# A change to a kernel

A Trainium2 kernel in raw Bass. Each change is traced through the code before it is run; then its result is given, and at the end why.

## The inputs

The reference program's inputs, by name, type and shape:

~~~text
x: float32 [16, 112, 256]
ctx_1024: float32 [16, 375, 256]
mask_1x1xSxS2_if1: int32 [1, 1, 112, 375]
mask_BxS2_bf1: bool [16, 375]
L0_attn_Wqkv: float32 [256, 768]
L0_attn_bqkv: float32 [768]
L0_attn_Wproj: float32 [256, 256]
L0_attn_bproj: float32 [256]
L0_attn_gamma: float32 []
L0_xattn_W_q: float32 [256, 256]
L0_xattn_W_k: float32 [256, 256]
L0_xattn_W_v: float32 [256, 256]
L0_xattn_W_o: float32 [256, 256]
L0_ffn_gate_w: float32 [256, 8]
L0_ffn_gate_b: float32 [8]
L0_ffn_w1: float32 [8, 256, 1024]
L0_ffn_b1: float32 [8, 1024]
L0_ffn_w2: float32 [8, 1024, 256]
L0_ffn_b2: float32 [8, 256]
L0_ffn_ws1: float32 [256, 1024]
L0_ffn_bs1: float32 [1024]
L0_ffn_ws2: float32 [1024, 256]
L0_ffn_bs2: float32 [256]
L1_attn_Wq: float32 [256, 256]
L1_attn_bq: float32 [256]
L1_attn_Wk: float32 [256, 256]
L1_attn_bk: float32 [256]
L1_attn_Wv: float32 [256, 256]
L1_attn_bv: float32 [256]
L1_attn_Wo: float32 [256, 256]
L1_attn_bo: float32 [256]
L1_attn_J_attn: float32 [16, 16, 16]
L1_attn_lambda_attn: float32 []
L1_xattn_W_q: float32 [256, 256]
L1_xattn_b_q: float32 [256]
L1_xattn_W_kv: float32 [256, 512]
L1_xattn_b_kv: float32 [512]
L1_xattn_W_o: float32 [256, 256]
L1_xattn_b_o: float32 [256]
L1_ffn_q_w: float32 [1024, 256]
L1_ffn_k_w: float32 [1024, 256]
L1_ffn_v_w: float32 [64, 256, 128]
L1_ffn_o_w: float32 [64, 128, 256]
L1_ffn_sel_v_w: float32 [64, 256]
L1_ffn_sel_o_w: float32 [64, 256]
L1_ffn_route_scale: float32 [1]
~~~

## The kernel

This version passes the check below. Parts that the changes do not touch are left out, as marked.

~~~python
from contextlib import ExitStack
import concourse.bass as bass
from concourse import mybir
F32 = mybir.dt.float32
F32R = mybir.dt.float32r
U8 = mybir.dt.uint8
I32 = mybir.dt.int32
BF16 = mybir.dt.bfloat16
ALU = mybir.AluOpType
ACT = mybir.ActivationFunctionType
AX = mybir.AxisListType
B, T, D = 16, 112, 256
TOK = B * T
P = 128
DC = D // P
S2 = 375
KT, KP = 3, 125
CB = 4
NC = B // CB
CT = CB * T
ST = 2 * P
H, HD = 16, 16
EPS = 1e-5
NEG = 4.0e9
ds = bass.ds
# ... lines 26 to 42 left out
    def sem(self, name):
        self.sems.append(self.nc.alloc_semaphore(f"{self.name}_{name}"))
        return self.sems[-1]
    def block(self):
        return self.stack.enter_context(self.nc.Block())
class Chain:
    def __init__(self, engine, sem, base=0):
        self.engine, self.sem, self.base, self.n = engine, sem, base, 0
    def link(self, instruction, passed=None):
        self.n += 1
        instruction.then_inc(self.sem, 1)
        if passed is None:
            self.engine.wait_ge(self.sem, self.base + self.n)
        else:
            wait_apart(self.engine, passed, (self.sem, self.base + self.n))
def wait(engine, sem, count):
    if not isinstance(count, int) or count > 0:
        engine.wait_ge(sem, count)
def wait_apart(engine, passed, *waits):
    for sem, count in waits:
        wait(engine, sem, count)
    if not all(isinstance(count, int) for sem, count in waits):
        engine.sem_inc(passed, 1)
def split_product(nc, out, w, x, first=True, last=True):
    nc.tensor.matmul(out, w[0], x[0], start=first, stop=False)
    nc.tensor.matmul(out, w[0], x[1], start=False, stop=False)
    return nc.tensor.matmul(out, w[1], x[0], start=False, stop=last)
def rows(ap, n):
    return ap.rearrange("(a n) -> a n", a=1).broadcast_to([n, ap.shape[0]])
def column(ap, m):
    return ap[m * P:(m + 1) * P].rearrange("(p a) -> p a", a=1)
def stage_load(nc, x_in, x, xt, ident, pairs, gate):
    with Stage(nc, "load") as s:
        ps = s.banks("ps", 4)
        loaded = [s.sem(f"loaded{c}") for c in range(NC)]
        pairs_loaded, ident_zero, ident_ready = s.sem("pairs_loaded"), s.sem("ident_zero"), s.sem("ident_ready")
        transposed, xt_ready = s.sem("transposed"), s.sem("xt_ready")
# ... lines 80 to 97 left out
        def _(pe):
            pe.wait_ge(ident_ready, 1)
            for c in range(NC):
                pe.wait_ge(loaded[c], 16)
                for d in range(DC):
                    n = c * DC + d
                    if n >= 4:
                        pe.wait_ge(xt_ready, n - 3)
# ... lines 106 to 110 left out
        def _(act):
            for n in range(NC * DC):
                c, d = n // DC, n % DC
                act.wait_ge(transposed, n + 1)
                nc.scalar.copy(xt[:, d, c * CT:(c + 1) * CT], ps[:, n % 4, 0:CT]).then_inc(xt_ready, 1)
def stage_decay_attention(nc, x, xt, ident, w, wp, qk_bias, v_bias, y_bias, gam, ahead):
    with Stage(nc, "decay") as s:
        power = s.sb("power", [T, T])
        mask = s.sb("mask", [T, T])
        half = s.sb("half", [T, CB])
        xs = s.sb("xs", [P, DC, CT])
        qk = s.sb("qk", [P, 4, CT])
        v = s.sb("v", [T, CB, D])
        sc = s.sb("sc", [T, CB, T])
        mx = s.sb("mx", [T, CB])
        e = s.sb("e", [T, CB, T])
        rs = s.sb("rs", [T, CB])
        ri = s.sb("ri", [T, CB])
        pr = s.sb("pr", [T, CB, T])
        pt = s.sb("pt", [T, CB, T])
        o = s.sb("o", [P, DC, CT])
        y = s.sb("y", [T, CB, D])
        st = s.sb("st", [T, CB, 6])
        mv = s.sb("mv", [T, CB, 2])
        var = s.sb("var", [T, CB])
        rstd = s.sb("rstd", [T, CB])
        xn = s.sb("xn", [T, CB, D])
        ps = s.banks("ps", 8)
        act_passed, dve_passed = s.sem("act_passed"), s.sem("dve_passed")
        mask_ready, pool_chain = s.sem("mask_ready"), s.sem("pool_chain")
        half_ready = s.sem("half_ready")
        xs_ready, qk_done, v_done, qk_ready = (s.sem(n) for n in ("xs_ready", "qk_done", "v_done", "qk_ready"))
        chain = s.sem("chain")
# ... lines 144 to 152 stand in the diff
                step(c, False, False)
            step(NC - 1, False, True)
        @block.sync
        def _(sp):
            for tile, source, sem in ahead:
                sp.dma_start(tile, source).then_inc(sem, 16)
        @block.gpsimd
        def _(pool):
            c = Chain(pool, pool_chain)
            pool.memset(half[:], -0.5).then_inc(half_ready, 1)
            c.link(pool.iota(power[:], pattern=[[-1, T]], base=0, channel_multiplier=1,
                             allow_small_or_imprecise_dtypes=True))
            c.link(pool.tensor_scalar_max(power[:], power[:], 0.0))
            c.link(pool.tensor_tensor(mask[:], gam[:].broadcast_to([T, T]), power[:], ALU.pow))
            pool.affine_select(out=mask[:], in_=mask[:], compare_op=ALU.is_ge, fill=0.0, base=0,
                               pattern=[[-1, T]], channel_multiplier=1).then_inc(mask_ready, 1)
            with pool.Fori(0, NC) as c:
                pool.wait_ge(var_ready, c + 1)
                pool.tensor_tensor(rstd[:], var[:], half[:], ALU.pow).then_inc(rstd_ready, 1)
                pool.wait_ge(xn_ready, c + 1)
# ... lines 173 to 186 stand in the diff
                    for k in range(DC):
                        last = nc.tensor.matmul(ps[0:T, 4 + j // 2, (j % 2) * D:(j % 2 + 1) * D],
                                                xs[:, k, j * T:(j + 1) * T], w[:, k, 2 * D:3 * D],
                                                start=k == 0, stop=k == DC - 1)
                last.then_inc(v_done, 1)
            def turn_out(c):
# ... lines 193 to 199 stand in the diff
                pe.wait_ge(qk_ready, 4 * c + 4)
                for j in range(CB):
                    for k in range(DC):
# ... lines 203 to 218 stand in the diff
                        last = nc.tensor.matmul(ps[:, d, j * T:(j + 1) * T], v[:, j, d * P:(d + 1) * P],
# ... lines 220 to 232 stand in the diff
        def _(act):
            def queries_keys(c):
                for m in range(4):
                    act.wait_ge(qk_done, 4 * c + m + 1)
                    if m == 0:
                        wait(act, s_done, c)
                    nc.scalar.activation(qk[:, m, :], ps[:, m, 0:CT], ACT.Identity,
                                         bias=qk_bias[:, m:m + 1]).then_inc(qk_ready, 1)
# ... lines 241 to 259 stand in the diff
            nc.scalar.copy(xs[:], xt[:, :, 0:CT]).then_inc(xs_ready, 1)
            queries_keys(0)
            over_chunks(act, step)
            store_turned(NC - 1)
        @block.vector
        def _(dve):
            def values(c, ch):
# ... lines 267 to 293 stand in the diff
                for j in range(CB):
# ... lines 295 to 309 stand in the diff
            over_chunks(dve, step)
def stage_cross_attention(nc, name, x, xt, ident, ctx, wraw, w_loaded, cx_raw, ctx_loaded, transposed, constants,
                          const_loaded, mask, mask_by_batch, ahead):
    with Stage(nc, name) as s:
        QW, KW, VW, OW = range(4)
        wt = [s.sb(f"w{n}", [P, DC, D]) for n in range(4)]
        w = [wt[n] if transposed[n] else wraw[:, n] for n in range(4)]
        biases = constants is not None
        qk_bias, v_bias, o_bias = constants or (s.sb("qk_bias", [P, 2, DC]), s.sb("v_bias", [P, D]), s.sb("o_bias", [T, D]))
        half = s.sb("half", [T, 1])
        cx = s.sb("cx", [P, DC, S2])
        PAIR = 2 * HD
        KEYS = S2 + S2 % 2
        ks = s.sb("ks", [P, 2 * DC, S2], F32R)
        qs = s.sb("qs", [P, 2 * DC, T], F32R)
        k_dram = [s.dram(f"k_dram{b}", [2 * D, S2]) for b in range(2)]
        q_dram = [s.dram(f"q_dram{b}", [2 * D, T]) for b in range(2)]
        kk = [s.sb(f"k{b}", [3 * PAIR, H // 2, KEYS], F32R) for b in range(2)]
        q = [s.sb(f"q{b}", [3 * PAIR, H // 2, 2, T], F32R) for b in range(2)]
# ... lines 329 to 331 left out
        NB = 8
        sc = s.sb("sc", [T, NB, S2])
        mn = [s.sb(f"mn{b}", [T, H]) for b in range(2)]
        pr = s.sb("pr", [T, NB, S2])
        rs = [s.sb(f"rs{b}", [T, H]) for b in range(2)]
        pt = s.sb("pt", [KP, NB, KT * T])
        osb = s.sb("osb", [P, 4 * T])
        ri = s.sb("ri", [T, H])
# ... lines 340 to 347 left out
        ps = s.banks("ps", 8)
        FRONT, SCORES, TURNED, OUT, TAIL = 0, 2, 4, 6, 7
        dve_passed, sp_passed, pool_passed = s.sem("dve_passed"), s.sem("sp_passed"), s.sem("pool_passed")
# ... lines 351 to 356 left out
        x_stored = s.sem("x_stored")
        s_done, s_max, exped, t_done = (s.sem(n) for n in ("s_done", "s_max", "exped", "t_done"))
# ... lines 359 to 361 left out
        xn_ready, xt_done, xt_ready, chain = (s.sem(n) for n in ("xn_ready", "xt_done", "xt_ready", "chain"))
        CHAIN = 5
# ... lines 364 to 374 left out
        def over_batches(engine, batch):
            batch(0, 0, "first")
            with engine.Fori(0, (B - 4) // 2) as i:
# ... lines 378 to 392 left out
        def wait_front_read(engine, g, u):
# ... lines 394 to 399 left out
            if u in (C0, C1):
                engine.wait_ge(f_act, act_count(g, u))
            else:
                engine.wait_ge(f_dve, dve_count(g, u))
        def wait_turned_read(engine, b, h):
# ... lines 405 to 408 left out
            engine.wait_ge(pt_act if h % 2 == 1 else pt_dve, b * (H // 2) + h // 2 + 1)
        @block.sync
        def _(sp):
            def load_context(b, parity):
                if not (isinstance(b, int) and b < 2):
                    wait_apart(sp, sp_passed, (f_done, done_count(b - 3, C1)))
                sp.dma_start(cx_raw[parity], ctx[ds(b, 1)].rearrange("a (k p) d -> p (a k) d", p=KP))\
                  .then_inc(ctx_loaded[parity], 16)
            def load_mask(b, parity):
                wait_apart(sp, sp_passed, (mask_ready, b - 1))
                sp.dma_start(mask_raw[parity][:], mask[ds(b, 1)].broadcast_to([T, S2]))\
# ... lines 420 to 429 left out
            def stack(b, parity):
                wait_apart(sp, sp_passed, (q_stored, (b + 1) * 16))
                wait_apart(sp, sp_passed, (s_done, (b - 1) * H))
# ... lines 433 to 445 left out
            if not mask_by_batch:
                sp.dma_start(mask_raw[0][:], mask).then_inc(mask_loaded[0], 16)
# ... lines 448 to 465 left out
            batch(0, 0, "first")
            with sp.Fori(0, (B - 6) // 2) as i:
# ... lines 468 to 476 left out
        def _(pool):
# ... lines 478 to 489 left out
            def convert_mask(b, parity):
                wait_apart(pool, pool_passed, (mask_loaded[parity], (b - parity) * 8 + 16), (s_max, (b - 1) * H))
                pool.tensor_scalar(masked[parity][:], mask_raw[parity][:], -1.0, NEG * 1e20, ALU.add, ALU.mult)\
# ... lines 493 to 495 left out
            def batch(b, parity, kind):
                if mask_by_batch and kind != "last":
                    convert_mask(b + 1, 1 - parity)
                if kind != "first":
                    normalise(b - 1)
            def normalise(b):
                pool.wait_ge(var_ready, b + 1)
                pool.tensor_tensor(rstd[:], var[:], half[:], ALU.pow).then_inc(rstd_ready, 1)
                pool.wait_ge(xn_ready, b + 1)
                pool.tensor_copy(x[:, ds(b, 1), :], xn[:].unsqueeze(1)).then_inc(x_stored, 1)
            over_batches(pool, batch)
            normalise(B - 1)
        @block.tensor
        def _(pe):
# ... lines 510 to 518 left out
            def front(g, parity, u):
# ... lines 520 to 533 left out
                elif u == Q:
                    for m in range(DC):
                        for k in range(DC):
                            last = nc.tensor.matmul(bank[:, m * T:(m + 1) * T],
                                                    w[QW][:, k, m * P:(m + 1) * P], xt[:, k, ds((g + 1) * T, T)],
# ... lines 539 to 546 left out
            def scores(b, parity, h):
# ... lines 548 to 552 left out
                nc.tensor.matmul(ps[0:T, SCORES + h % 2, 0:KEYS], q[parity][:, h // 2, h % 2, :],
                                 kk[parity][:, h // 2, :], start=True, stop=True).then_inc(s_done, 1)
            def turn(b, h):
                pe.wait_ge(exped, b * H + h + 1)
                wait_turned_read(pe, b, h - 2)
                for t in range(KT):
                    last = nc.tensor.transpose(ps[0:KP, TURNED + h % 2, t * T:(t + 1) * T],
                                               pr[:, h % NB, t * KP:(t + 1) * KP], ident[0:T, 0:T])
                last.then_inc(t_done, 1)
            def values(b, parity, g):
                wait_turned_read(pe, b, g * QUAD + QUAD - 2)
                wait_turned_read(pe, b, g * QUAD + QUAD - 1)
                if g == 0:
                    wait(pe, o_read, b)
                for t in range(KT):
                    for j in range(QUAD):
                        h = g * QUAD + j
                        last = nc.tensor.matmul(ps[j * 32:j * 32 + 32, OUT, g * T:(g + 1) * T], vv[parity][:, t, h, :],
                                                pt[:, h % NB, t * T:(t + 1) * T], start=t == 0, stop=t == KT - 1)
                last.then_inc(pv_done, 1)
            def tail(b, part):
# ... lines 574 to 590 left out
                else:
                    pe.wait_ge(xn_ready, b + 1)
                    for k in range(DC):
                        last = nc.tensor.transpose(ps[:, TAIL, k * T:(k + 1) * T], xn[:, k * P:(k + 1) * P], ident[0:T, 0:T])
                    last.then_inc(xt_done, 1)
            TAIL_AT = {6: 0, 8: 1, 10: 2, 14: 3}
            FRONT_AT = {2: V0, 4: V1, 6: V2, 7: C0, 8: C1, 10: Q, 12: K0, 14: K1}
            def batch(b, parity, kind):
                first, units = kind == "first", units_of(kind)
                for i in range(H):
# ... lines 601 to 603 left out
                    elif not first:
# ... lines 605 to 608 left out
                    if not first and i in TAIL_AT:
                        tail(b - 1, TAIL_AT[i])
                    if i in VALUES_AT:
                        values(b, parity, VALUES_AT[i])
                    elif i in VALUES_OF_LAST and not first:
                        values(b - 1, 1 - parity, VALUES_OF_LAST[i])
# ... lines 615 to 621 left out
            for g in VALUES_OF_LAST.values():
                values(B - 1, 1, g)
# ... lines 624 to 626 left out
        def _(act):
# ... lines 628 to 649 left out
            def exponent(b, parity, h):
                act.wait_ge(s_max, b * H + h + 1)
                wait(act, t_done, b * H + h - NB + 1)
                nc.scalar.activation(pr[:, h % NB, :], sc[:, h % NB, :], ACT.Exp, bias=mn[parity][:, h:h + 1],
                                     scale=-1.0, accum_out=rs[parity][:, h:h + 1]).then_inc(exped, 1)
# ... lines 655 to 658 left out
            def tail(b, part):
# ... lines 660 to 666 left out
                else:
                    act.wait_ge(xt_done, b + 1)
                    nc.scalar.copy(xt[:, :, ds(b * T, T)], ps[:, TAIL, 0:DC * T].rearrange("p (a b) -> p a b", a=DC))\
                        .then_inc(xt_ready, 1)
            TAIL_AT = {5: 0, 9: 1, 15: 2}
            FRONT_AT = {7: C0, 8: C1, 10: Q, 12: K0, 14: K1}
            def batch(b, parity, kind):
                first, units = kind == "first", units_of(kind)
                for i in range(H):
                    if not first and TAIL_AT.get(i) == 0:
                        tail(b - 1, 0)
                    if (i - EL) % 2 == 1:
                        if i >= EL:
                            evacuate(b, i - EL)
                        elif not first:
# ... lines 682 to 685 left out
                    if not first and TAIL_AT.get(i, 0) > 0:
# ... lines 687 to 697 left out
        def _(dve):
            pre = Chain(dve, chain)
# ... lines 700 to 703 left out
            if not mask_by_batch:
                dve.wait_ge(mask_loaded[0], 16)
                pre.link(nc.vector.tensor_scalar(masked[0][:], mask_raw[0][:], 0, NEG, ALU.not_equal, ALU.mult))
                pre.link(nc.vector.tensor_scalar_add(masked[0][:], masked[0][:], -NEG))
            before = pre.n
            def front(g, parity, u):
# ... lines 710 to 716 left out
                else:
                    dve.wait_ge(f_act, act_count(g, u))
                    if u == Q:
                        for m in range(DC):
                            last = nc.vector.scalar_tensor_tensor(out=qs[:, DC + m, :], in0=bank[:, m * T:(m + 1) * T],
                                                                  scalar=qk_bias[:, 0, m:m + 1],
                                                                  in1=qs[:, m, :].bitcast(F32),
                                                                  op0=ALU.add, op1=ALU.subtract)
                    else:
                        last = nc.vector.scalar_tensor_tensor(out=ks[:, DC + u - K0, :], in0=bank[:, 0:S2],
                                                              scalar=qk_bias[:, 1, u - K0:u - K0 + 1],
                                                              in1=ks[:, u - K0, :].bitcast(F32),
                                                              op0=ALU.add, op1=ALU.subtract)
                last.then_inc(f_dve, 1)
            def maximum(b, parity, h):
                wait_apart(dve, dve_passed, (s_done, b * H + h + 1), (exped, b * H + h - NB + 1))
# ... lines 733 to 740 left out
            def tail(b, parity, part, ch):
                if part == 0:
                    dve.wait_ge(exped, b * H + H)
                    ch.link(nc.vector.reciprocal(ri[:], rs[parity][:]))
                    dve.wait_ge(t1_done, b + 1)
                    nc.vector.tensor_tensor(otok[:], ps[0:T, TAIL, :].rearrange("p (h e) -> p h e", e=32)[:, :, 0:HD],
                                            ri[:].unsqueeze(2).broadcast_to([T, H, HD]), ALU.mult).then_inc(otok_ready, 1)
# ... lines 748 to 754 left out
                else:
                    dve.wait_ge(rstd_ready, b + 1)
                    wait(dve, x_stored, b)
                    nc.vector.tensor_scalar(xn[:], y[:], mv[:, 0:1], rstd[:], ALU.subtract, ALU.mult).then_inc(xn_ready, 1)
            TAIL_AT = {7: 0, 11: 1, 13: 2}
            FRONT_AT = {5: V0, 6: V1, 7: V2, 11: Q, 13: K0, 15: K1}
            def batch(b, parity, kind):
                first, units = kind == "first", units_of(kind)
# ... lines 763 to 789 left out
def stage_coupled_attention(nc, x, xt, ident, wraw, w_loaded, constants, const_loaded, J, ahead, ahead_turned):
    with Stage(nc, "coupled") as s:
        QW, KW, VW, OW = range(4)
        GH = 4
        G = H // GH
# ... lines 795 to 808 left out
        NB = 2
        sc = s.sb("sc", [T, NB, GH, T])
        mx = s.sb("mx", [T, NB, GH])
        pr = s.sb("pr", [T, NB, GH, T])
        rs = [s.sb(f"rs{b}", [T, H]) for b in range(2)]
        pt = s.sb("pt", [T, NB, GH, T])
        osb = s.sb("osb", [P, 4 * T])
        ri = s.sb("ri", [T, H])
# ... lines 817 to 824 left out
        ps = s.banks("ps", 8)
        FRONT, SCORES, TURNED, OUT, TAIL = 0, 2, 4, 6, 7
        dve_passed, J_loaded = s.sem("dve_passed"), s.sem("J_loaded")
        w_turned, w_ready, J_zero = (s.sem(n) for n in ("w_turned", "w_ready", "J_zero"))
        pool_chain, const_ready, v_zero, x_stored = (s.sem(n) for n in ("pool_chain", "const_ready", "v_zero", "x_stored"))
        xs_ready, qk_done, v_done, j_done = (s.sem(n) for n in ("xs_ready", "qk_done", "v_done", "j_done"))
        qk_ready, tanh_ready, v_ready, qj_ready, k_ready = (s.sem(n) for n in ("qk_ready", "tanh_ready", "v_ready", "qj_ready", "k_ready"))
        s_done, shifted, exped, summed, t_done, pt_ready, pv_done = (
            s.sem(n) for n in ("s_done", "shifted", "exped", "summed", "t_done", "pt_ready", "pv_done"))
        o_read, t1_done, otok_ready, t2_done = (s.sem(n) for n in ("o_read", "t1_done", "otok_ready", "t2_done"))
        o_ready, y_done, var_ready, rstd_ready = (s.sem(n) for n in ("o_ready", "y_done", "var_ready", "rstd_ready"))
        xn_ready, xt_done, xt_ready, chain = (s.sem(n) for n in ("xn_ready", "xt_done", "xt_ready", "chain"))
        CHAIN = G + 5
# ... lines 838 to 859 left out
        def _(pool):
# ... lines 861 to 871 left out
            def normalise(b):
                pool.wait_ge(var_ready, b + 1)
                pool.tensor_tensor(rstd[:], var[:], half[:], ALU.pow).then_inc(rstd_ready, 1)
                pool.wait_ge(xn_ready, b + 1)
                pool.tensor_copy(x[:, ds(b, 1), :], xn[:].unsqueeze(1)).then_inc(x_stored, 1)
# ... lines 877 to 882 left out
        def _(pe):
# ... lines 884 to 917 left out
            def scores(b, parity, g):
# ... lines 919 to 922 left out
                wait(pe, shifted, b * G + g - 1)
# ... lines 924 to 927 left out
                nc.tensor.matmul(bank, qj[parity][:, c, :], knm[parity][:, c, h:h + GH, :].rearrange("p a b -> p (a b)"),
                                 start=False, stop=True).then_inc(s_done, 1)
            def turn(b, g):
                pe.wait_ge(exped, b * G + g + 1)
# ... lines 932 to 935 left out
            def values(b, parity, g):
                pe.wait_ge(pt_ready, b * G + g + 1)
                if g == 0:
                    wait(pe, o_read, b)
                    pe.wait_ge(v_ready, b + 1)
                for j in range(GH):
                    last = nc.tensor.matmul(ps[j * 32:j * 32 + 32, OUT, g * T:(g + 1) * T], vv[parity][:, g * GH + j, :],
                                            pt[:, g % NB, j, :], start=True, stop=True)
                last.then_inc(pv_done, 1)
            def tail(b, part):
# ... lines 946 to 962 left out
                else:
                    pe.wait_ge(xn_ready, b + 1)
                    for k in range(DC):
                        last = nc.tensor.transpose(ps[:, TAIL, k * T:(k + 1) * T], xn[:, k * P:(k + 1) * P], ident[0:T, 0:T])
                    last.then_inc(xt_done, 1)
# ... lines 968 to 1002 left out
        def _(act):
# ... lines 1004 to 1007 left out
            def front(b, parity, u):
                bank = ps[:, FRONT + u % 2, :]
                if u == 0:
                    wait(act, v_done, b)
                    nc.scalar.copy(xs[:], xt[:, :, ds(b * T, T)]).then_inc(xs_ready, 1)
                elif u == 1:
# ... lines 1014 to 1022 left out
                    last.then_inc(qk_ready, 1)
                    act.wait_ge(qk_ready, b + 1)
                    nc.scalar.activation(qn[:], q[parity][:], ACT.Tanh).then_inc(tanh_ready, 1)
                elif u in (2, 3):
                    wait(act, s_done, (b - 1) * G)
# ... lines 1028 to 1036 left out
            def exponent(b, g):
                act.wait_ge(shifted, b * G + g + 1)
                wait(act, t_done, b * G + g - NB + 1)
                wait(act, summed, b * G + g - NB + 1)
                nc.scalar.activation(pr[:, g % NB], sc[:, g % NB], ACT.Exp, scale=0.25).then_inc(exped, 1)
# ... lines 1042 to 1046 left out
            def tail(b, part):
# ... lines 1048 to 1054 left out
                else:
                    act.wait_ge(xt_done, b + 1)
                    nc.scalar.copy(xt[:, :, ds(b * T, T)], ps[:, TAIL, 0:DC * T].rearrange("p (a b) -> p a b", a=DC))\
                        .then_inc(xt_ready, 1)
# ... lines 1059 to 1084 left out
        def _(dve):
# ... lines 1086 to 1089 left out
            def front(b, parity, u):
# ... lines 1091 to 1094 left out
                else:
                    dve.wait_ge(qk_ready, b + 1)
# ... lines 1097 to 1099 left out
            def shift(b, g, ch):
                dve.wait_ge(s_done, b * G + g + 1)
                bank = ps[0:T, SCORES + g % 2, 0:GH * T].rearrange("p (a b) -> p a b", a=GH)
                ch.link(nc.vector.reduce_max(mx[:, g % NB], bank, axis=AX.X))
                wait(dve, exped, b * G + g - NB + 1)
                nc.vector.tensor_tensor(sc[:, g % NB], bank, mx[:, g % NB].unsqueeze(2).broadcast_to([T, GH, T]),
                                        ALU.subtract).then_inc(shifted, 1)
            def total(b, parity, g):
                dve.wait_ge(exped, b * G + g + 1)
                nc.vector.reduce_sum(rs[parity][:, g * GH:(g + 1) * GH], pr[:, g % NB], axis=AX.X).then_inc(summed, 1)
            def tail(b, parity, part, ch):
                if part == 0:
# ... lines 1112 to 1114 left out
                    nc.vector.tensor_tensor(otok[:], ps[0:T, TAIL, :].rearrange("p (h e) -> p h e", e=32)[:, :, 0:HD],
                                            ri[:].unsqueeze(2).broadcast_to([T, H, HD]), ALU.mult).then_inc(otok_ready, 1)
# ... lines 1117 to 1123 left out
                else:
                    dve.wait_ge(rstd_ready, b + 1)
                    wait(dve, x_stored, b)
                    nc.vector.tensor_scalar(xn[:], y[:], mv[:, 0:1], rstd[:], ALU.subtract, ALU.mult).then_inc(xn_ready, 1)
# ... lines 1128 to 1151 left out
def split_tokens(nc, act, dve, xt, xh, xl, high_ready, low_ready):
    for c in range(NC):
        cols = slice(c * CT, (c + 1) * CT)
        if act is not None:
            nc.scalar.copy(xh[:, :, cols], xt[:, :, cols]).then_inc(high_ready, 1)
        if dve is not None:
            dve.wait_ge(high_ready, c + 1)
            nc.vector.tensor_sub(xl[:, :, cols], xt[:, :, cols], xh[:, :, cols].bitcast(F32)).then_inc(low_ready, 1)
# ... lines 1160 to 1179 left out
def stage_experts(nc, x, xt, ident, gw, gb, w1_raw, w2_raw, gates_loaded, w1_loaded, w2_loaded, x_acc, in_place, ahead,
# ... lines 1181 to 1183 left out
    TILES = slot_tiles(E)
# ... lines 1185 to 1191 left out
    with Stage(nc, "experts") as s:
# ... lines 1193 to 1197 left out
        before, ones = s.sb("before", [T, T]), s.sb("ones", [T, T])
# ... lines 1199 to 1233 left out
        ps = s.banks("ps", 8)
# ... lines 1235 to 1237 left out
        gap_ready, exped, comb_ready, comb_turned, comb_t_ready = (
            s.sem(n) for n in ("gap_ready", "exped", "comb_ready", "comb_turned", "comb_t_ready"))
# ... lines 1240 to 1252 left out
        half_ready, norm_chain, var_ready, rstd_ready, x_ready, xt_done, xt_ready = (
            s.sem(n) for n in ("half_ready", "norm_chain", "var_ready", "rstd_ready", "x_ready", "xt_done", "xt_ready"))
# ... lines 1255 to 1330 left out
        def _(pool):
# ... lines 1332 to 1348 left out
            for i, (raw, high, low) in enumerate(w2_pieces(0)):
                pool.wait_ge(w2_high, i + 1)
                pool.tensor_tensor(low, raw, high.bitcast(F32), ALU.subtract).then_inc(w2_low, 1)
# ... lines 1352 to 1377 left out
        def _(pe):
# ... lines 1379 to 1487 left out
            for c in range(NC):
                pe.wait_ge(x_ready, c + 1)
                wait(pe, xt_ready, (c - 1) * DC)
                for k in range(DC):
# ... lines 1492 to 1494 left out
                    last.then_inc(xt_done, 1)
        @block.scalar
        def _(act):
            def split_x(n):
                if n >= 2:
                    act.wait_ge(up_done, (n - 1) * HT)
                if tile_of(n) is None:
                    c = chunk_of(n)
                    nc.scalar.copy(xh[:, n % 2], xt[:, :, c * CT:(c + 1) * CT]).then_inc(x_high, 1)
# ... lines 1504 to 1521 left out
            nc.scalar.copy(lt, ps[:, XT_BANK, 0:CT]).then_inc(lt_ready, 1)
# ... lines 1523 to 1527 left out
            for n in range(ITEMS + 1):
                t = tile_of(n)
                if t is not None:
                    e = act.value_load(owner[0:1, t:t + 1], min_val=0, max_val=E - 1)
                    nc.scalar.copy(b1c[n % 2][:], b1_all[:, ds(e * HT, HT)]).then_inc(bc_ready, 1)
                    act.wait_ge(bc_ready, t + 1)
                for j in range(HT):
# ... lines 1535 to 1543 left out
                    if n == 0 and j == 7:
                        act.wait_ge(gap_ready, 1)
                        nc.scalar.activation(share[:], work[:], ACT.Exp).then_inc(exped, 1)
                    if n == 1 and j in (2, 3, 4, 5):
                        c = j - 2
                        act.wait_ge(comb_turned, c + 1)
                        nc.scalar.copy(comb_t[:, c * CT:(c + 1) * CT], ps[0:E + 1, XT_BANK, 0:CT]).then_inc(comb_t_ready, 1)
# ... lines 1551 to 1568 left out
            for c in range(NC):
                for k in range(DC):
                    act.wait_ge(xt_done, c * DC + k + 1)
                    nc.scalar.copy(xt[:, k, c * CT:(c + 1) * CT], ps[:, (DOWN, UP)[c % 2] + k, 0:CT]).then_inc(xt_ready, 1)
        @block.vector
        def _(dve):
            def routing():
# ... lines 1576 to 1658 left out
                dve.wait_ge(exped, 1)
# ... lines 1660 to 1681 left out
            def take_down(n):
# ... lines 1683 to 1685 left out
                if tile_of(n) is None:
                    c = chunk_of(n)
                    nc.vector.tensor_tensor(y_t[:], banks, xt[:, :, c * CT:(c + 1) * CT], ALU.add).then_inc(y_read, 1)
# ... lines 1689 to 1714 left out
            def statistics(c):
                part = range(c * CB, c * CB + CB)
                for b in part:
                    last = nc.vector.bn_stats(st[:, b, :], x[:, b, :])
                ch.link(last)
                for b in part:
                    last = nc.vector.bn_aggr(mv[:, b, :], st[:, b, :])
                ch.link(last)
                nc.vector.tensor_scalar_add(var[:, c * CB:(c + 1) * CB], mv[:, c * CB:(c + 1) * CB, 1], EPS)\
                    .then_inc(var_ready, 1)
# ... lines 1725 to 1780 left out
        ps = s.banks("ps", 5)
# ... lines 1782 to 1809 left out
def prepare_head(nc, dve, ch, ramp, scale, ex, h, gate, best, second, work, sel1, sel2, chosen, chosen_ready, gts,
# ... lines 1811 to 1820 left out
    nc.vector.tensor_tensor(both[:], sel[0][:, :, 1, :], sel[1][:, :, 1, :], ALU.add).then_inc(both_ready, 1)
# ... lines 1822 to 1881 left out
    ch.link(nc.vector.scalar_tensor_tensor(out=place[:], in0=z[:].unsqueeze(1).broadcast_to([T, B, E]),
                                           scalar=float(ST), in1=place[:], op0=ALU.mult, op1=ALU.add))
# ... lines 1884 to 1892 left out
def stage_switch(nc, x, out, xt, xh, xl, ident, v_raw, v_loaded, qk_raw, qk_loaded, q_w, k_w, v_w, o_w, route_scale, ex,
# ... lines 1894 to 1896 left out
    TILES = slot_tiles(E)
# ... lines 1898 to 1904 left out
    with Stage(nc, "switch") as s:
        scale = s.sb("scale", [T, 1])
        ramp = s.sb("ramp", [T, E])
        before, ones = s.sb("before", [T, T]), s.sb("ones", [T, T])
# ... lines 1909 to 1929 left out
        mx = s.sb("mx", [T, CB])
        sc = s.sb("sc", [T, CB, T])
        pr = s.sb("pr", [T, CB, T])
        pt = s.sb("pt", [T, CB, T])
        rs = s.sb("rs", [T, CB])
        ri = s.sb("ri", [T, CB])
# ... lines 1936 to 1946 left out
        ps = s.banks("ps", 8)
# ... lines 1948 to 1981 left out
        def tiles_at(when, p, b, n):
            at = p * HALVES + 2 * b + n
            first = max((p - 2) * TILES, 0)
# ... lines 1985 to 1997 left out
        def _(sp):
# ... lines 1999 to 2007 left out
            def load_tile(g):
# ... lines 2009 to 2019 left out
                sp.dma_start(ow[i][:].unsqueeze(1), o_w[ds(e, 1)].rearrange("a p d -> p a d")).then_inc(ow_loaded[i], 16)
# ... lines 2021 to 2101 left out
        def _(pe):
# ... lines 2103 to 2120 left out
            def values(h, b, n):
                slot = h * B + b
                if b == 0:
                    pe.wait_ge(vw_low, h * DC + DC)
                wait(pe, (v_act, v_dve)[n], slot)
                for k in range(DC):
                    last = split_product(nc, ps[0:T, VALUES + n, :], [a[:, k, b * T:(b + 1) * T] for a in (xh, xl)],
                                         [a[:, k, n * EH * PW:(n + 1) * EH * PW] for a in vw[h % 2]],
                                         k == 0, k == DC - 1)
                last.then_inc(values_done, 1)
# ... lines 2131 to 2199 left out
        def _(act):
# ... lines 2201 to 2207 left out
            def values(h, b):
                slot = h * B + b
                if b == 0:
                    act.wait_ge(chosen_ready, h + 1)
                wait(act, v_added, slot - 1)
                act.wait_ge(values_done, slot * 2 + 1)
                for e in range(EH):
                    last = nc.scalar.activation(vt[b % 2][:, e, :], ps[0:T, VALUES, e * PW:(e + 1) * PW], ACT.Copy,
                                                scale=chosen[h % 2][:, b, e:e + 1])
                last.then_inc(v_act, 1)
# ... lines 2218 to 2231 left out
            def store_turned(g):
                act.wait_ge(turned, g + 1)
                wait(act, prod_done, g - 1)
                nc.scalar.copy(ct[g % 2][:], ps[:, x_bank(g), 0:ST]).then_inc(ct_ready, 1)
# ... lines 2236 to 2267 left out
        def _(dve):
# ... lines 2269 to 2278 left out
            def values(h, b):
                slot = h * B + b
                dve.wait_ge(values_done, slot * 2 + 2)
                dve.wait_ge(v_act, slot + 1)
                for e in range(EH):
                    part = vt[b % 2][:, e, :]
                    last = nc.vector.scalar_tensor_tensor(out=part, in0=ps[0:T, VALUES + 1, e * PW:(e + 1) * PW],
                                                          scalar=chosen[h % 2][:, b, EH + e:EH + e + 1], in1=part,
                                                          op0=ALU.mult, op1=ALU.add)
                last.then_inc(v_dve, 1)
                dve.wait_ge(v_dve, slot + 1)
                nc.vector.tensor_tensor(v_half[:], vt[b % 2][:, 0:EH // 2, :], vt[b % 2][:, EH // 2:EH, :], ALU.add)\
                    .then_inc(v_added, 1)
                dve.wait_ge(v_added, slot + 1)
                wait(dve, c_done, (h - 1) * NC + b // CB + 1)
                nc.vector.tensor_tensor(v[:, b, :], v_half[:, 0, :], v_half[:, 1, :], ALU.add).then_inc(v_ready, 1)
# ... lines 2295 to 2323 left out
            def statistics(c):
                part = range(c * CB, c * CB + CB)
                dve.wait_ge(combined, LAST + (c + 1) * CB)
                for b in part:
                    last = nc.vector.bn_stats(st[:, b, :], x[:, b, :])
                norm.link(last)
                for b in part:
                    last = nc.vector.bn_aggr(mv[:, b, :], st[:, b, :])
                norm.link(last)
                nc.vector.tensor_scalar_add(var[:, c * CB:(c + 1) * CB], mv[:, c * CB:(c + 1) * CB, 1], EPS)\
                    .then_inc(var_ready, 1)
            def normalise(c):
                dve.wait_ge(rstd_ready, c + 1)
                for b in range(c * CB, c * CB + CB):
                    last = nc.vector.tensor_scalar(x[:, b, :], x[:, b, :], mv[:, b, 0:1], rstd[:, b:b + 1],
                                                   ALU.subtract, ALU.mult)
                last.then_inc(row_ready, 1)
# ... lines 2341 to 2391 left out
def build(nc, i, out, stages=(1, 2, 3, 4, 5, 6)):
    with Stage(nc, "all") as s:
        x = s.sb("x", [T, B, D])
        xt = s.sb("xt", [P, DC, TOK])
# ... lines 2396 to 2424 left out
        if 1 in stages:
            with Stage(nc, "first") as f:
                w, wp = f.sb("w", [P, DC, 3 * D]), f.sb("wp", [P, DC, D])
                qk_bias, gamma = f.sb("qk_bias", [P, 4]), f.sb("gamma", [T, 1])
                v_bias, y_bias = f.sb("v_bias", [T, D]), f.sb("y_bias", [T, D])
# ... lines 2430 to 2504 left out
~~~

## The check

Each version is built for the chip and then run in the instruction-level simulator with its race detector on. The run must end, and the outputs must be finite and agree with the reference within bounds. A version can fail by a data race, a semaphore race, a deadlock, NaN or inf, wrong values, a read of memory that it has not written, or a refusal by the build. The simulator fills memory that was never written with NaN and refuses most reads of bytes that still belong to an earlier tile.

## Change 1, to the kernel above

~~~diff
--- before.py
+++ after.py
@@ -144,9 +144,9 @@
         s_done, shifted, exped, normed = s.sem("s_done"), s.sem("shifted"), s.sem("exped"), s.sem("normed")
         t_done, pt_ready, o_done, o_ready = (s.sem(n) for n in ("t_done", "pt_ready", "o_done", "o_ready"))
         y_done, var_ready, rstd_ready, xn_ready = (s.sem(n) for n in ("y_done", "var_ready", "rstd_ready", "xn_ready"))
-        xt_done, xt_ready, x_stored = s.sem("xt_done"), s.sem("xt_ready"), s.sem("x_stored")
+        xt_done, xt_ready, x_stored, y_added = (s.sem(n) for n in ("xt_done", "xt_ready", "x_stored", "y_added"))
         block = s.block()
-        CHAIN = 12
+        CHAIN = 11
         def over_chunks(engine, step):
             step(0, True, False)
             with engine.Fori(1, NC - 1) as c:
@@ -173,14 +173,16 @@
                 pool.tensor_copy(x[:, ds(c * CB, CB), :], xn[:]).then_inc(x_stored, 1)
         @block.tensor
         def _(pe):
-            def project(c):
+            def project_queries_keys(c):
                 pe.wait_ge(xs_ready, c + 1)
                 for m in range(4):
+                    if m == 2:
+                        wait(pe, y_added, c - 1)
                     for k in range(DC):
                         last = nc.tensor.matmul(ps[:, m, 0:CT], w[:, k, m * P:(m + 1) * P], xs[:, k, :],
                                                 start=k == 0, stop=k == DC - 1)
                     last.then_inc(qk_done, 1)
-                wait(pe, xt_ready, DC * c - DC)
+            def project_values(c):
                 if isinstance(c, int) and c == 1:
                     pe.wait_ge(chain, CB)
                 for j in range(CB):
@@ -193,7 +195,7 @@
                 pe.wait_ge(xn_ready, c + 1)
                 for d in range(DC):
                     for j in range(CB):
-                        last = nc.tensor.transpose(ps[:, 4 + d, j * T:(j + 1) * T],
+                        last = nc.tensor.transpose(ps[:, 2 + d, j * T:(j + 1) * T],
                                                    xn[:, j, d * P:(d + 1) * P], ident[0:T, 0:T])
                     last.then_inc(xt_done, 1)
             def step(c, first, last_chunk):
@@ -203,16 +205,18 @@
                         last = nc.tensor.matmul(ps[0:T, 6, j * T:(j + 1) * T], qk[:, k, j * T:(j + 1) * T],
                                                 qk[:, 2 + k, j * T:(j + 1) * T], start=k == 0, stop=k == DC - 1)
                 last.then_inc(s_done, 1)
-                if not first:
-                    turn_out(c - 1)
                 if not last_chunk:
-                    project(c + 1)
+                    project_queries_keys(c + 1)
+                    project_values(c + 1)
+                    pe.wait_ge(qk_ready, 4 * c + 8)
+                    if not first:
+                        turn_out(c - 1)
                 pe.wait_ge(normed, c + 1)
                 for j in range(CB):
                     last = nc.tensor.transpose(ps[0:T, 7, j * T:(j + 1) * T], pr[:, j, :], ident[0:T, 0:T])
                 last.then_inc(t_done, 1)
-                if not last_chunk:
-                    pe.wait_ge(qk_ready, 4 * c + 8)
+                if last_chunk:
+                    turn_out(c - 1)
                 pe.wait_ge(pt_ready, c + 1)
                 for d in range(DC):
                     for j in range(CB):
@@ -220,13 +224,15 @@
                                                 pt[:, j, :], start=True, stop=True)
                     last.then_inc(o_done, 1)
                 pe.wait_ge(o_ready, DC * c + DC)
+                wait(pe, xt_ready, DC * c)
                 for j in range(CB):
                     for k in range(DC):
                         last = nc.tensor.matmul(ps[0:T, 2 + j // 2, (j % 2) * D:(j % 2 + 1) * D],
                                                 o[:, k, j * T:(j + 1) * T], wp[:, k, :],
                                                 start=k == 0, stop=k == DC - 1)
                 last.then_inc(y_done, 1)
-            project(0)
+            project_queries_keys(0)
+            project_values(0)
             over_chunks(pe, step)
             turn_out(NC - 1)
         @block.scalar
@@ -241,19 +247,22 @@
             def store_turned(c):
                 for d in range(DC):
                     wait_apart(act, act_passed, (xt_done, DC * c + d + 1))
-                    nc.scalar.copy(xt[:, d, ds(c * CT, CT)], ps[:, 4 + d, 0:CT]).then_inc(xt_ready, 1)
+                    nc.scalar.copy(xt[:, d, ds(c * CT, CT)], ps[:, 2 + d, 0:CT]).then_inc(xt_ready, 1)
             def step(c, first, last_chunk):
                 if not last_chunk:
                     wait_apart(act, act_passed, (v_done, c + 1))
                     nc.scalar.copy(xs[:], xt[:, :, ds((c + 1) * CT, CT)]).then_inc(xs_ready, 1)
-                if not first:
-                    store_turned(c - 1)
+                if first:
+                    queries_keys(c + 1)
                 act.wait_ge(shifted, c + 1)
                 nc.scalar.activation(e[:], sc[:], ACT.Exp, scale=1.0 / 16.0).then_inc(exped, 1)
-                if not last_chunk:
+                if not first and not last_chunk:
                     queries_keys(c + 1)
+                    store_turned(c - 1)
                 act.wait_ge(t_done, c + 1)
                 nc.scalar.copy(pt[:].rearrange("p a b -> p (a b)"), ps[0:T, 7, 0:CT]).then_inc(pt_ready, 1)
+                if last_chunk:
+                    store_turned(c - 1)
                 for d in range(DC):
                     act.wait_ge(o_done, DC * c + d + 1)
                     nc.scalar.copy(o[:, d, :], ps[:, d, 0:CT]).then_inc(o_ready, 1)
@@ -267,27 +276,12 @@
                 dve.wait_ge(v_done, c + 1)
                 for j in range(CB):
                     ch.link(nc.vector.tensor_add(v[:, j, :], ps[0:T, 4 + j // 2, (j % 2) * D:(j % 2 + 1) * D], v_bias[:]))
-            def step(c, first, last_chunk):
-                ch = Chain(dve, chain, CB + c * CHAIN)
-                dve.wait_ge(s_done, c + 1)
-                ch.link(nc.vector.tensor_tensor(sc[:], ps[0:T, 6, 0:CT].rearrange("p (a b) -> p a b", a=CB),
-                                                mask[:].unsqueeze(1).broadcast_to([T, CB, T]), ALU.mult))
-                ch.link(nc.vector.reduce_max(mx[:], sc[:], axis=AX.X))
-                nc.vector.tensor_tensor(sc[:], sc[:], mx[:].unsqueeze(2).broadcast_to([T, CB, T]),
-                                        ALU.subtract).then_inc(shifted, 1)
-                dve.wait_ge(exped, c + 1)
-                ch.link(nc.vector.reduce_sum(rs[:], e[:], axis=AX.X))
-                ch.link(nc.vector.reciprocal(ri[:], rs[:]))
-                nc.vector.tensor_tensor(pr[:], e[:], ri[:].unsqueeze(2).broadcast_to([T, CB, T]),
-                                        ALU.mult).then_inc(normed, 1)
-                ch.link(nc.vector.tensor_tensor(y[:], x[:, ds(c * CB, CB), :],
-                                                y_bias[:].unsqueeze(1).broadcast_to([T, CB, D]), ALU.add))
-                if not last_chunk:
-                    dve.wait_ge(o_done, DC * c + DC)
-                    values(c + 1, ch)
+            def add_output(c):
                 dve.wait_ge(y_done, c + 1)
-                ch.link(nc.vector.tensor_add(y[:].rearrange("p (a b) d -> p a (b d)", a=2), ps[0:T, 2:4, :],
-                                             y[:].rearrange("p (a b) d -> p a (b d)", a=2)))
+                nc.vector.tensor_add(y[:].rearrange("p (a b) d -> p a (b d)", a=2), ps[0:T, 2:4, :],
+                                     y[:].rearrange("p (a b) d -> p a (b d)", a=2)).then_inc(y_added, 1)
+                dve.wait_ge(y_added, c + 1)
+            def statistics(c, ch):
                 for j in range(CB):
                     last = nc.vector.bn_stats(st[:, j, :], y[:, j, :])
                 ch.link(last, dve_passed)
@@ -295,15 +289,48 @@
                     last = nc.vector.bn_aggr(mv[:, j, :], st[:, j, :])
                 ch.link(last)
                 nc.vector.tensor_scalar_add(var[:], mv[:, :, 1], EPS).then_inc(var_ready, 1)
+            def normalise(c):
                 dve.wait_ge(rstd_ready, c + 1)
-                if not first:
-                    dve.wait_ge(xt_done, DC * c)
+                wait(dve, xt_done, DC * c)
+                wait_apart(dve, dve_passed, (x_stored, c))
                 for j in range(CB):
                     last = nc.vector.tensor_scalar(xn[:, j, :], y[:, j, :], mv[:, j, 0:1], rstd[:, j:j + 1],
                                                    ALU.subtract, ALU.mult)
                 last.then_inc(xn_ready, 1)
-                dve.wait_ge(x_stored, c + 1)
-                assert ch.n == CHAIN - (CB if last_chunk else 0), ch.n
+            def probabilities(c, ch):
+                dve.wait_ge(exped, c + 1)
+                ch.link(nc.vector.reduce_sum(rs[:], e[:], axis=AX.X))
+                ch.link(nc.vector.reciprocal(ri[:], rs[:]))
+                nc.vector.tensor_tensor(pr[:], e[:], ri[:].unsqueeze(2).broadcast_to([T, CB, T]),
+                                        ALU.mult).then_inc(normed, 1)
+            def step(c, first, last_chunk):
+                ch = Chain(dve, chain, CB if first else CB + 9 + c * CHAIN - CHAIN)
+                dve.wait_ge(s_done, c + 1)
+                ch.link(nc.vector.tensor_tensor(sc[:], ps[0:T, 6, 0:CT].rearrange("p (a b) -> p a b", a=CB),
+                                                mask[:].unsqueeze(1).broadcast_to([T, CB, T]), ALU.mult))
+                ch.link(nc.vector.reduce_max(mx[:], sc[:], axis=AX.X))
+                nc.vector.tensor_tensor(sc[:], sc[:], mx[:].unsqueeze(2).broadcast_to([T, CB, T]),
+                                        ALU.subtract).then_inc(shifted, 1)
+                if not first:
+                    add_output(c - 1)
+                if last_chunk:
+                    probabilities(c, ch)
+                if not first:
+                    statistics(c - 1, ch)
+                if not last_chunk:
+                    probabilities(c, ch)
+                if not first:
+                    normalise(c - 1)
+                ch.link(nc.vector.tensor_tensor(y[:], x[:, ds(c * CB, CB), :],
+                                                y_bias[:].unsqueeze(1).broadcast_to([T, CB, D]), ALU.add))
+                if not last_chunk:
+                    dve.wait_ge(o_done, DC * c + DC)
+                    values(c + 1, ch)
+                else:
+                    add_output(c)
+                    statistics(c, ch)
+                    normalise(c)
+                assert ch.n == (9 if first else 9 if last_chunk else CHAIN), ch.n
             values(0, Chain(dve, chain))
             dve.wait_ge(mask_ready, 1)
             dve.wait_ge(half_ready, 1)
~~~

### Trace

1. Hunks, in order.
 - Semaphore `y_added` is added and `CHAIN` goes from 12 to 11.
 - PE `project` is split. Its `xt_ready` wait goes, and a `y_added` wait at m == 2 arrives.
 - `turn_out` moves from banks 4,5 to banks 2,3.
 - In the PE step, `turn_out(c-1)` goes after the projections and the `qk_ready` wait, or after the `pr` transposes in the last chunk. `wait(pe, xt_ready, DC * c)` precedes the y product.
 - ACT `store_turned` reads banks 2,3. `queries_keys` and `store_turned` are reordered.
 - DVE is split into `add_output`, `statistics`, `normalise` and `probabilities`. Output work for c-1 moves into step c. The `x_stored` wait moves into `normalise`.
 No tile changes size.

2. Loop shape: NC=4, DC=2, CB=4. Steps are 0 (first), 1 and 2 (register), 3 (last).
 Chain count:
 - First: product 1, max 1, sum and reciprocal 2, y 1, values 4 = 9.
 - Middle: 2 + statistics 2 + probabilities 2 + y 1 + values 4 = 11.
 - Last: 2+2+2+1+2 = 9.
 Bases are `CB` = 4, then 4+9+(c-1)*11 = 13, 24, 35. After step 0 the count is 13, after step 1 it is 24, after step 2 it is 35. The bases and the assert agree.

3. Do banks 2,3 survive `project_queries_keys(c+1)` at m=2,3?
 - Step 0: `wait(pe, y_added, 0)` is skipped. The earlier content is the chunk-0 projection, and ACT's reads are covered by `qk_ready` 4.
 - Step 1 writes chunk 2 and waits for `y_added` 1, which is DVE's read of y(0).
 - Step 2 waits for 2.
 The transposes of c-2 in those banks were read by ACT before `xt_ready` DC*(c-1), which PE awaited before y(c-1). Ordered.

4. Do banks 4,5 survive `project_values(c+1)` now that `turn_out` no longer stands before it?
 - In step 0, `pe.wait_ge(chain, CB)` covers DVE's four linked reads of chunk 0.
 - In step 1, chunk 2 overwrites chunk 1. `y_added` 1 comes from `add_output(0)` in DVE step 1, and DVE can issue it only after the linked waits of `values(1, ch)` at the end of step 0. PE passed `y_added` 1 in the preceding call.
 - Step 2 is the same with 2.
 The removed `xt_ready` wait guarded transposes that have left these banks.

5. `turn_out(c-1)` into banks 2,3.
 - In steps 1 and 2, `pe.wait_ge(qk_ready, 4 * c + 8)` shows that ACT read all four projection banks. Waiting for `xn_ready` c puts it after `add_output(c-1)`.
 - Step 3 has no projection, and `xn_ready` 3 covers the read of y(2).
 - y(c) then waits for `xt_ready` DC*c: 0, 2, 4, 6. Those are exactly the counts after `store_turned(c-1)`.
 - Final `turn_out(3)` waits for `xn_ready` 4, after DVE's read of y(3).
 ACT reads `ps[:, 2 + d]`, matching PE.

6. Banks 0,1: o(c) must follow ACT's projection reads. Step 0 waits for `qk_ready` 8, step 1 for 12, step 2 for 16. Step 3 needs only `o_ready` 6, passed in step 2. The next projection follows `o_ready` 2c+2. Banks 6 and 7: scores(c) come after `normed` c, so after the score read. Transposes of c follow `pt_ready` c.

7. Can step 0 block? PE issues scores(0), then projection 1, needing `xs_ready` 2. ACT gives it after `v_done` 1. ACT runs `queries_keys(1)` before the exponent: `qk_done` 5..8 and `s_done` 1 need only PE, whose `chain` wait comes later and is met by `values(0)`. DVE raises `shifted` 1, ACT `exped` 1, DVE `normed` 1, PE `t_done` 1, ACT `pt_ready`, then `o_done`. DVE's `values(1)` needs `v_done` 2, already issued. y(0) needs nothing of turn 0. It advances.

8. Can a middle step block? Take c=1.
 - PE waits at `y_added` 1. DVE needs `s_done` 2, earlier on PE, and `y_done` 1, from step 0.
 - ACT's exponent needs `shifted` 2, which DVE issues before `add_output(0)`. ACT then takes `qk_done` 9..12.
 - DVE `statistics(0)` gives `var_ready` 1, Pool `rstd_ready` 1. `probabilities(1)` needs `exped` 2. `normalise(0)` has zero counts for `xt_done` and `x_stored`.
 - PE then turns chunk 0, ACT stores it, and PE transposes `pr`, which needs `normed` 2.
 For c=2, `normalise(1)` waits for `xt_done` 2 and `x_stored` 1, both produced from `xn_ready` 1. No cycle.

9. Step 3. DVE: scores, `add_output(2)`, probabilities, statistics, `normalise(2)` with `xt_done` 4 and `x_stored` 2. PE: `normed` 4, transposes, `turn_out(2)` on `xn_ready` 3. ACT: `pt`, then `store_turned(2)`, then o. DVE then runs `add_output(3)` on `y_done` 4 and `normalise(3)` with `xt_done` 6, `x_stored` 3. All counts are reachable.

10. SBUF reuse.
 - `xn`: the next write follows both readers, PE through `xt_done` DC*c and Pool through `x_stored` c.
 - `var`: rewritten after DVE has passed the previous `rstd_ready`.
 - `rstd`: Pool writes again after `xn_ready`, so after DVE's reads.
 - `mv`: its next `bn_aggr` follows several linked waits after `normalise`.
 - `qk`: ACT's overwrite waits for `s_done` c+1. `xs`: overwritten after `v_done`.
 - `v`: overwritten after `o_done` 2c+2. `e`: ACT has seen `t_done` of the previous chunk, after `normed`.
 - `x`: Pool writes chunk c-1 while DVE reads chunk c, disjoint.

11. `y` is tighter. In steps 1–3 `normalise(c-1)` reads `y[:, 3, :]` and increments only `xn_ready`. The next DVE instruction is the add writing all of `y` for chunk c, with no wait between. The removed `x_stored` wait used to separate them. Is this a race? It is a write after a read on one engine. The Trainium skill's Vector page says the next op does not start until the eight-stage pipe empties, and its measured stale cases are read-after-write. An earlier read has therefore consumed its input before the later write. Reads after writes are guarded: y-add is linked before `add_output`, and `add_output` waits for `y_added` before `bn_stats`. How the race detector treats this write-after-read is not printed, so some risk stays.

12. Single-source semaphores: `y_added` is raised only by DVE, with counts 1..4 following its own wait. `wait_apart` on `x_stored` mirrors existing register waits. Operands of `add_output` are unchanged: one PSUM input, one SBUF input.

13. Every cross-engine overwrite has a wait, and each wait has a reachable increment. The riskiest new access is the projection over banks 2–5, closed by `wait(pe, y_added, c - 1)`. The remaining doubt is the same-engine reuse of `y`, more likely accepted under in-order execution than flagged. The forecast is a pass, with a data race as the main alternative.

Verdict before the run: it passes the check (chance of passing: 80 in 100).

### Result

The version failed with a data race.

~~~text
RaceCondition: Single-core race (core 0)
WRITE(decay_y) without proper synchronization with prior op READ(decay_y) which is DVE instruction #32, but this WRITE is only synchronized with DVE instructions through #30.
Prior Instruction I-626 : DVE TensorScalarPtr out=[dt.float32@decay_xn_set:[[1024, 112], [1, 256]]] in=[dt.float32@decay_y_set:[[1024, 112], [1, 256]], dt.float32@decay_mv_set:[[8, 112], [1, 1]], dt.float32@decay_rstd_set:[[4, 112], [1, 1]]] op0=AluOpType.subtract reverse0=False op1=AluOpType.mult reverse1=False apply_transpose=False is_tensor_scalar_addr=False is_scalar_tensor_tensor=False is_tensor_tensor_scan=False negate_second_output=False 
Current Instruction I-630 : DVE TensorTensor out=[dt.float32@decay_y_set:[[1024, 112], [1, 1024]]] in=[dt.float32@all_x_set:R[DVE_tmp_637][[4096, 112], [1, 1024]], dt.float32@first_y_bias_set:[[256, 112], [0, 4], [1, 256]]] op=AluOpType.add  update:S[decay_chain]++1
~~~

## Trying a fix

Step 11 found this fault and accepted it. READ #32 is the first `normalise(0)` instruction in step 1 (I-626). WRITE I-630 is the `y` add four instructions later. The synchronization through #30 is the linked reciprocal, which precedes the `normed` product #31. A wait on `xn_ready` is missing.

~~~diff
--- before.py
+++ after.py
@@ -322,4 +322,5 @@
                 if not first:
                     normalise(c - 1)
+                    wait_apart(dve, dve_passed, (xn_ready, c))
                 ch.link(nc.vector.tensor_tensor(y[:], x[:, ds(c * CB, CB), :],
                                                 y_bias[:].unsqueeze(1).broadcast_to([T, CB, D]), ALU.add))
~~~

`normalise(c - 1)` raises `xn_ready` to c on its last instruction, so the wait covers all four reads of `y` before the add in steps 1 to 3. DVE has already issued that increment, so no deadlock arises. `chain` counts stay as they were, and the helper only adds increments of `dve_passed` in the loop. A recount of the other same-engine reuses finds links or waits between them. A second fault hidden by this one remains the main risk. Chance of passing: 86 in 100.

The patched version passed the check.

The run confirms that waiting for `xn_ready` at c between `normalise(c - 1)` and the `y` add removes the race, and that no hidden second fault stops the check; the patched version was not run on a chip. The patch cures the fault by real ordering and keeps the whole change. It gives up only issuing the `y` add before `normalise(c - 1)` has completed. The printed code shows no other place to mend.

## Why change 1 failed

The rule, taken from the message, is that DVE program order does not count as synchronization: a write behind an earlier read of the same bytes needs a wait that covers the read's completion, or an explicit drain. `link` waits only after its own instruction, so it did not guard the write that it carries. Before the change, the wait for `x_stored` at the end of the step did.

Harm on a chip is unclear. The Trainium skill's Vector page says the next op does not start until the pipe empties, but also that an op not held starts earlier. Its measured same-engine failures are reads after writes, while the pair here is a write after a read.

The trace in hindsight. Step 11 found the exact pair and that the removed `x_stored` wait "used to separate them", then excused it. It rested on the pipe-empties sentence of the Vector page and left out that page's qualification that an op not held starts earlier. It said that the detector's treatment was not printed, yet step 13 forecast that the reuse would be accepted under in-order execution. A statement about the engine does not tell what the checker counts.

The printed code pointed the other way. The old step ended with `dve.wait_ge(x_stored, c + 1)`. Pool raises that count only after `pool.wait_ge(xn_ready, c + 1)`, so it covered the reads of `y` before the next step. The change kept only `(x_stored, c)` ahead of the reads, which proves the previous chunk's copy and not this one's reads. The patched version puts a wait behind the reads again, directly on `xn_ready`.

Step 13 named the bank 2 to 5 projection as the riskiest access; the reuse of `y` was riskier. The chain counts 9, 11 and 9 and the bases 13, 24 and 35 recount correctly.

To carry over. When a software-pipelining change moves a wait from after a read to before it, check that the next write of the same bytes, even on the same Vector queue, still follows a semaphore wait that covers the read's completion, or an explicit drain.
